# A change to a kernel

A Trainium2 kernel in raw Bass. Each change is traced through the code before it is run; then its result is given, and at the end why.

## The inputs

From the reference program:

~~~python
kernel_name = 'mk_gnn_resnorm_d2_gnn_r32_b1bfe8'
~~~

The reference program's inputs, by name, type and shape:

~~~text
x: float32 [3125, 16]
src: int32 [100000]
dst: int32 [100000]
edge_attr_16: float32 [100000, 16]
L0_gnn_W_msg: float32 [16, 256]
L0_gnn_b_msg: float32 [256]
L0_gnn_W_attn: float32 [16, 256]
L0_gnn_b_attn: float32 [256]
L1_gnn_eps1: float32 []
L1_gnn_w1a: float32 [16, 16]
L1_gnn_b1a: float32 [16]
L1_gnn_w1b: float32 [16, 16]
L1_gnn_b1b: float32 [16]
L1_gnn_eps2: float32 []
L1_gnn_w2a: float32 [16, 16]
L1_gnn_b2a: float32 [16]
L1_gnn_w2b: float32 [16, 16]
L1_gnn_b2b: float32 [16]
~~~

## The kernel

This version passes the check below. Parts that the changes do not touch are left out, as marked.

~~~python
from contextlib import ExitStack
import concourse.bass as bass
from concourse import mybir
F32 = mybir.dt.float32
BF16 = mybir.dt.bfloat16
FP16 = mybir.dt.float16
I32 = mybir.dt.int32
ALU = mybir.AluOpType
ACT = mybir.ActivationFunctionType
AX = mybir.AxisListType
P = 128
N = 3125
E = 100000
F = 16
C = F * F
NT = -(-N // P)
NP = NT * P
G = 8
GROUPS = (E + N * (G - 1)) // G
T = -(-GROUPS // (3 * P)) * 3
S = T * P
ROW = 102
KROWS = 100
SR = 256
SROWS = -(-E // SR)
STEPS = -(-(T + NT) // 4) * 4
WIN = 20
NW = NP // WIN
WG = 8
CW = WIN * NT
EU = 3
UNITS = -(-E // (EU * P))
ET = UNITS * EU
LOOPS = ((E // G) // (3 * P) + 1, T // 3)
JOINS = ((E // G // P + NT + 3) // 4, STEPS // 4)
CH = 3 * P
BIG = 1.0e30
FAR = 3.0e38
FLAG = N
PREP = 8
PP = 125
PC = E // PP // PREP
EPS = 1e-5
EXACT = 256
BLOCKS = [(n0, min(512, NP - n0)) for n0 in range(0, NP, 512)]
NB = len(BLOCKS)
assert GROUPS <= S and PP * PC * PREP == E and NW % WG == 0 and NW * WIN == NP
def ge(eng, sema, value):
    if not isinstance(value, int) or value > 0:
        eng.wait_ge(sema, value)
def program(nc, x, src, dst, ef, w_msg, b_msg, w_att, b_att, gin, out):
    with ExitStack() as ctx:
        def sem(name):
            return ctx.enter_context(nc.semaphore(name))
        def sb(name, shape, dt, at=ctx):
            return at.enter_context(nc.sbuf_tensor(name, shape, dt))
        def dram(name, shape, dt):
            return nc.dram_tensor(name, shape, dt).ap()
# ... lines 59 to 66 left out
        fence_d = dram("fence_d", (S + 1,), BF16)
        left_d = dram("left_d", (NW, P, CW), BF16)
        extra_d = dram("extra_d", (3 * F, NP), F32)
        group_sums = dram("group_sums", (T, P, 3 * C), F32)
        bank = [ctx.enter_context(nc.psum_tensor(f"bank{i}", [P, 512], F32)) for i in range(8)]
# ... lines 72 to 74 left out
        iotaf = sb("iotaf", [P, P], F32)
        iota_key = sb("iota_key", [P, CW], FP16)
        iota_lo = sb("iota_lo", [P, P], FP16)
        ones_row = sb("ones_row", [1, P], F32)
        w500 = sb("w500", [P, NW], F32)
        wst = sb("wst", [KROWS, 2 * C], BF16)
        own_t = sb("own_t", [P, T], F32)
# ... lines 82 to 84 left out
        step_w128 = sb("step_w128", [P, STEPS], F32)
        win_unit = sb("win_unit", [1, NW + 1], I32)
        kb = sb("kb", [P, ET], F32)
        lo = sb("lo", [P, ET], BF16)
# ... lines 89 to 108 left out
        rl_i = sb("rl_i", [1, SROWS], I32, search)
        rl_f = sb("rl_f", [1, max(SROWS, 3 * (NW + 1) + 2)], F32, search)
        rl_b = sb("rl_b", [P, SROWS], F32, search)
        less = sb("less", [P, NT, SROWS], BF16, search)
# ... lines 113 to 169 left out
        st2 = sb("st2", [P, NT], F32, level2)
        level2.close()
        levels.close()
        levelx = ExitStack()
        x_sb = sb("x_sb", [P, NT, F], F32, levelx)
        sum0 = sb("sum0", [P, NT, F], F32, levelx)
        square0 = sb("square0", [P, NT, F], F32, levelx)
        levelx.close()
        ginx = ExitStack()
        cnt = sb("cnt", [P, NT, NP], BF16, ginx)
        hot_lo = sb("hot_lo", [P, EU, P], BF16, ginx)
        hot_sq = sb("hot_sq", [P, EU - 1, P], BF16, ginx)
        minus_lo = sb("minus_lo", [P, ET], F32, ginx)
        hot_key = sb("hot_key", [P, EU, CW], BF16, ginx)
        one_col = sb("one_col", [P, 1], F32, ginx)
        zero_b = sb("zero_b", [P, CW], BF16, ginx)
        xs = sb("xs", [P, NT, 3, F], BF16, ginx)
        xr = sb("xr", [P, NT, F], F32, ginx)
        xt = sb("xt", [F, 2, 512], F32, ginx)
        agg = sb("agg", [3 * F, 2, 512], F32, ginx)
        ut = sb("ut", [F, 2, 512], F32, ginx)
        gw = sb("gw", [3 * F, 2, F], F32, ginx)
        gwe = sb("gwe", [F, 2, F], F32, ginx)
        gb = sb("gb", [F, 2, F], F32, ginx)
        gba = sb("gba", [F, 2], F32, ginx)
        gbb = sb("gbb", [1, 2, F], F32, ginx)
        geps = sb("geps", [F, 2], F32, ginx)
        left = sb("left", [P, CW], BF16, ginx)
        left_any = sb("left_any", [P, CW], BF16, ginx)
        left_p = sb("left_p", [P, 1], F32, ginx)
        left_1 = sb("left_1", [1, 1], F32, ginx)
        flag = sb("flag", [1, 1], I32, ginx)
        left_sums = sb("left_sums", [3 * F, WIN], F32, ginx)
        extra = sb("extra", [3 * F, 512], F32, ginx)
        hn = sb("hn", [P, NT, F], F32, ginx)
        hn2 = sb("hn2", [P, NT, F], F32, ginx)
        ginx.close()
        (const_ready, pool_step, dve_step, in_x, in_last, in_src, pad_out, last_ready, last_bcast, rows_found, search_in,
         start_ready, start_turned, start_kept, start_out, row_in, row_ready, row_out, nm_in, nm_turned, scatter_ready,
         scattered, table_in, carry_ready, carry_turned, carry_scanned, carry_back, owner_ready, owner_out, owner_in,
         fence_ready, fence_out, owners_turned, tables_ready, w_in, w_split, w_out, wk_ready, wk_bcast, er_in, er_ready,
         er_turned, fill_ready, rows_high, rows_resid, rows_mid, rows_done, x_out, pre_fill, flag_done, tr_done, eft_done,
         mm_done, p1, p2, p3, exp_done, p5, sum_done, mtr_done, mev_done, sev_done, fence_in, scan_done, back_done, scans_ready, mc_done,
         mtb_done, sub_done, wexp_done, wmul_done, own_done, node_ps, node_add, ln_var, ln_sd, x1_ready, hot_ready,
         hot_used, win_ps, win_ev, gin_in, xs_ready, conv_ps, conv_ev, xt_ps, xt_ev, hid_ps, hid_ev, map2, lsm_e, lsm_s,
         lsm_l, y_ready, out_done, zero_ready, x_zero, lo_ready, sq_done, left_ready, left_or, left_out, left_past, any_ready, any_turned, flag_ready, zeros_out,
         left_in, left_ps, left_kept, sums_out, extra_in, agg_ready) = [sem(n) for n in (
             "const_ready pool_step dve_step in_x in_last in_src pad_out last_ready last_bcast rows_found search_in "
             "start_ready start_turned start_kept start_out row_in row_ready row_out nm_in nm_turned scatter_ready "
             "scattered table_in carry_ready carry_turned carry_scanned carry_back owner_ready owner_out owner_in "
             "fence_ready fence_out owners_turned tables_ready w_in w_split w_out wk_ready wk_bcast er_in er_ready "
             "er_turned fill_ready rows_high rows_resid rows_mid rows_done x_out pre_fill flag_done tr_done eft_done "
             "mm_done p1 p2 p3 exp_done p5 sum_done mtr_done mev_done sev_done fence_in scan_done back_done scans_ready mc_done "
             "mtb_done sub_done wexp_done wmul_done own_done node_ps node_add ln_var ln_sd x1_ready hot_ready "
             "hot_used win_ps win_ev gin_in xs_ready conv_ps conv_ev xt_ps xt_ev hid_ps hid_ev map2 lsm_e lsm_s "
             "lsm_l y_ready out_done zero_ready x_zero lo_ready sq_done left_ready left_or left_out left_past any_ready any_turned flag_ready zeros_out left_in left_ps left_kept sums_out extra_in agg_ready").split()]
        ef_ld = [sem(f"ef_ld{i}") for i in range(2)]
        rows_out = [sem(f"rows_out{i}") for i in range(2)]
        blk_in = [sem(f"blk_in{i}") for i in range(3)]
        h_in = [sem(f"h_in{i}") for i in range(3)]
        spill_out = [sem(f"spill_out{i}") for i in range(3)]
        md_in = [sem(f"md_in{i}") for i in range(4)]
        def loops(eng):
            return eng.value_load(counts[0:1, 0:1], min_val=LOOPS[0] - 3, max_val=LOOPS[1] - 3) + 3
        def joins(eng):
            return eng.value_load(counts[0:1, 1:2], min_val=JOINS[0] - 3, max_val=JOINS[1] - 3) + 3
        def dense_windows(eng):
            return eng.value_load(counts[0:1, 2:3], min_val=0, max_val=NW - 1) + 1
        def window_units(engine, v):
            return nc.values_load_multi_w_load_instructions(win_unit[0:1, bass.ds(WG * v, WG + 1)], [engine], min_val=0,
                                                            max_val=UNITS - 1)[1]
        block = ctx.enter_context(nc.Block())
        @block.sync
        def _(sp):
            sp.wait_ge(const_ready, 4)
            with nc.allow_non_contiguous_dma(reason="the last destination of each search row"):
                sp.dma_start(rl_i[0:1, 0:SROWS - 1],
                             dst[0:(SROWS - 1) * SR].rearrange("(a r c) -> a r c", a=1, c=SR)[:, :, SR - 1]).then_inc(in_last, 16)
            last = E - (SROWS - 1) * SR
            sp.dma_start(dst_rows[0:SROWS - 1, :], dst[0:(SROWS - 1) * SR].rearrange("(r c) -> r c", c=SR)).then_inc(pad_out, 16)
            sp.dma_start(dst_rows[SROWS - 1:SROWS, 0:last], dst[(SROWS - 1) * SR:E].rearrange("(a c) -> a c", a=1)).then_inc(pad_out, 16)
            sp.dma_start(dst_rows[SROWS - 1:SROWS, last:SR], pads_i[0:1, 0:SR - last]).then_inc(pad_out, 16)
            sp.dma_start(x_table[0:N, :], x).then_inc(x_out, 16)
            sp.dma_start(x_table[FLAG:FLAG + N, :].rearrange("(p r) f -> p (r f)", p=PP), ones_t[:, :]).then_inc(x_out, 16)
            sp.dma_start(group_table.rearrange("(t p) k -> t (p k)", p=P), pads[0:T, 0:4 * P]).then_inc(x_out, 16)
            sp.dma_start(edge_rows[E:E + G, :].rearrange("(a e) r -> a (e r)", a=1),
                         pads[0:1, 0:G * ROW // 2].bitcast(BF16)).then_inc(x_out, 16)
            sp.wait_ge(start_kept, 1)
            sp.dma_start(start_row_d[0:NP].rearrange("(t p) -> t p", p=P), start_t[:, :]).then_inc(start_out, 16)
            sp.dma_start(start_row_d[NP:NP + 8].rearrange("(a p) -> a p", a=1), pad_end[0:1, :]).then_inc(start_out, 16)
            sp.wait_ge(start_out, 32)
            sp.dma_start(r_a[0:1, :], start_row_d.rearrange("(a p) -> a p", a=1)).then_inc(row_in, 16)
            sp.dma_start(r_b[0:1, :], start_row_d[1:NP + 1].rearrange("(a p) -> a p", a=1)).then_inc(row_in, 16)
            sp.wait_ge(row_ready, 1)
            sp.dma_start(g0_row_d.rearrange("(a p) -> a p", a=1), r_g[0:1, :]).then_inc(row_out, 16)
            sp.dma_start(slot_row_d.rearrange("(a p) -> a p", a=1), r_c[0:1, :]).then_inc(row_out, 16)
            sp.wait_ge(row_out, 32)
            sp.dma_start(nm4[:, 0, :], g0_row_d.rearrange("(t p) -> t p", p=P)).then_inc(nm_in, 16)
            sp.dma_start(nm4[:, 1, :], slot_row_d.rearrange("(t p) -> t p", p=P)).then_inc(nm_in, 16)
            sp.dma_start(nm4[:, 2, :], start_row_d[1:NP + 1].rearrange("(t p) -> t p", p=P)).then_inc(nm_in, 16)
            sp.dma_start(nm4[:, 3, :], start_row_d[0:NP].rearrange("(t p) -> t p", p=P)).then_inc(nm_in, 16)
# ... lines 271 to 280 left out
            def spill(t, b):
                sp.wait_ge(sev_done, t + 1)
                sp.dma_start(group_sums[bass.ds(t, 1)].rearrange("a p c -> p (a c)"), spb[:, b, :]).then_inc(spill_out[b], 16)
            for t in range(3):
                spill(t, t)
            n3 = loops(sp)
            with sp.Fori(1, n3) as i:
                for b in range(3):
                    spill(3 * i + b, b)
# ... lines 290 to 294 left out
            def load(k, b):
                ge(sp, node_ps, k - 3)
                sp.nop(nofuse=True)
                tile = sp.value_load(step_tile[0:1, bass.ds(k, 1)], min_val=0, max_val=T - 1)
                sp.dma_start(md[:, b, :], group_sums[bass.ds(tile, 1)].rearrange("a p c -> p (a c)")).then_inc(md_in[b], 16)
            for k in range(4):
                load(k, k)
            with sp.Fori(1, joins(sp)) as i:
                for b in range(4):
                    load(4 * i + b, b)
            sp.wait_ge(x_zero, 1)
            sp.dma_start(x_sb[:, 0:NT - 1, :], x[0:(NT - 1) * P, :].rearrange("(t p) f -> p t f", p=P)).then_inc(in_x, 16)
            sp.dma_start(x_sb[0:N - (NT - 1) * P, NT - 1, :], x[(NT - 1) * P:N, :]).then_inc(in_x, 16)
            sp.wait_ge(x1_ready, 1)
            for c in range(2):
# ... lines 310 to 313 left out
                sp.dma_start(gb[:, c, :], wb).then_inc(gin_in, 16)
                with nc.allow_non_contiguous_dma(reason="a bias of 16, one on each partition"):
                    sp.dma_start(gba[:, c:c + 1], ba.rearrange("(f a) -> f a", a=1)).then_inc(gin_in, 16)
                sp.dma_start(gbb[0:1, c, :], bb.rearrange("(a f) -> a f", a=1)).then_inc(gin_in, 16)
                sp.dma_start(geps[:, c:c + 1], eps.rearrange("(a f) -> a f", a=1).to_broadcast([F, 1])).then_inc(gin_in, 16)
            hw = dense_windows(sp)
            with sp.Fori(0, hw) as w:
                sp.wait_ge(left_ready, w + 1)
                sp.nop(nofuse=True)
                sp.dma_start(left_d[bass.ds(w, 1)].rearrange("a p c -> p (a c)"), left[:, :]).then_inc(left_out, 16)
            sp.wait_ge(flag_ready, 1)
            some = sp.value_load(flag[0:1, 0:1], min_val=0, max_val=1)
            with sp.If(some == 1):
                sp.wait_ge(left_out, 16 * hw + 16)
                sp.nop(nofuse=True)
                for k in range(NP // 200):
                    sp.dma_start(extra_d[:, k * 200:(k + 1) * 200], zero_b[0:3 * F, 0:400].bitcast(F32)).then_inc(zeros_out, 16)
                sp.wait_ge(zeros_out, 16 * (NP // 200))
                for c in range(2):
                    with sp.Fori(0, hw) as w:
                        sp.dma_start(left[:, :], left_d[bass.ds(w, 1)].rearrange("a p c -> p (a c)")).then_inc(left_in, 16)
                        sp.wait_ge(left_kept, hw * c + w + 1)
                        sp.nop(nofuse=True)
                        sp.dma_start(extra_d[:, bass.ds(w * WIN, WIN)], left_sums[:, :]).then_inc(sums_out, 16)
                        sp.wait_ge(sums_out, (hw * c + w) * 16 + 16)
                        sp.nop(nofuse=True)
                    for q, (n0, n) in enumerate(BLOCKS):
                        ge(sp, agg_ready, c * NB + q)
                        sp.dma_start(extra[:, 0:n], extra_d[:, n0:n0 + n]).then_inc(extra_in, 16)
            sp.wait_ge(y_ready, 1)
            sp.dma_start(out[0:(NT - 1) * P, :].rearrange("(t p) f -> p t f", p=P), hn[:, 0:NT - 1, :]).then_inc(out_done, 16)
            sp.dma_start(out[(NT - 1) * P:N, :], hn[0:N - (NT - 1) * P, NT - 1, :]).then_inc(out_done, 16)
            sp.wait_ge(out_done, 32)
        @block.gpsimd
        def _(pool):
            done = [0]
            def link(ins):
                done[0] += 1
                ins.then_inc(pool_step, 1)
                pool.wait_ge(pool_step, done[0])
            def iota(t, pattern, channel=0):
                link(pool.iota(t, pattern, base=0, channel_multiplier=channel, allow_small_or_imprecise_dtypes=True))
# ... lines 356 to 361 left out
            iota(iotaf[:, :], [[1, P]])
            iota(iota_key[:, :], [[1, CW]])
            iota(iota_lo[:, :], [[1, P]])
            iota(node_id[:, :], [[P, NT]], 1)
            iota(w500[:, :], [[CW, NW]])
            for m in (identf, identb):
                link(pool.memset(m[:, :], 0.0))
                link(pool.affine_select(out=m[:, :], in_=m[:, :], compare_op=ALU.not_equal, fill=1.0, base=0,
                                        pattern=[[-1, P]], channel_multiplier=1))
            pool.sem_inc(const_ready, 4)
            pool.memset(rows[:, :, :, 96:99], 1.0).then_inc(pre_fill, 1)
            pool.memset(rows[:, :, :, 99:100], 0.0).then_inc(pre_fill, 1)
# ... lines 374 to 387 left out
            link(pool.memset(er[:, 1, :, :], -4 * NP))
            pool.sem_inc(fill_ready, 3)
            pool.wait_ge(scatter_ready, 1)
            pool.wait_ge(x_out, 64)
            for t in range(NT):
                pool.indirect_dma_start(group_table, bass.IndirectOffsetOnAxis(ap=slot_i[:, t:t + 1], axis=0),
                                        pay[:, t, :], None, bounds_check=S - 1, oob_is_err=False).then_inc(scattered, 16)
            pool.wait_ge(tables_ready, 1)
            base = done[0]
            def fetch(t, b):
                ge(pool, tr_done, t - 2)
                pool.nop(nofuse=True)
                pool.tensor_copy(estc[:, b:b + 1], est_i[:, bass.ds(t, 1)]).then_inc(pool_step, 1)
                pool.wait_ge(pool_step, base + 1 if isinstance(t, int) and t == 0 else base + 2 * t)
                pool.nop(nofuse=True)
                pool.indirect_dma_start(blk[:, b, :, :].rearrange("p g r -> p (g r)"), None, edge_rows,
                                        bass.IndirectOffsetOnAxis(ap=estc[:, b:b + 1], axis=0)).then_inc(blk_in[b], 16)
            def gather(t, b, i):
                pool.wait_ge(blk_in[b], 16 * (i + 1))
                ge(pool, h_in[b], 16 * G * i)
                ge(pool, p1, G * (t - 2))
                pool.nop(nofuse=True)
                srcs = blk[:, b, :, :].rearrange("p g r -> p (g r)").bitcast(I32)\
                    .rearrange("p (g r) -> p g r", g=G)[:, :, KROWS // 2]
                pool.tensor_tensor(idxi[:, b, :], srcs, empty[:, bass.ds(t * G, G)], ALU.add).then_inc(pool_step, 1)
                pool.wait_ge(pool_step, base + 2 * t + 3)
                pool.nop(nofuse=True)
                for j in range(G):
                    pool.indirect_dma_start(hb[:, b, j, :], None, x_table,
# ... lines 417 to 420 left out
            for t in range(3):
                fetch(t + 1, (t + 1) % 3)
                gather(t, t, 0)
            with pool.Fori(1, n3) as i:
                for b in range(3):
                    fetch(3 * i + b + 1, (b + 1) % 3)
# ... lines 427 to 429 left out
            pool.nop(nofuse=True)
            pool.memset(x_sb[:, :, :], 0.0).then_inc(x_zero, 1)
        @block.tensor
        def _(pe):
# ... lines 434 to 460 left out
            def turn(t, b):
                pe.wait_ge(flag_done, t + 1)
                ge(pe, eft_done, t)
                for j in range(G):
                    mm = pe.transpose(turned[0:KROWS, j * P:(j + 1) * P], blk[:, b, j, 0:KROWS], identb[:, :])
                mm.then_inc(tr_done, 1)
            def message(t, b, j):
                if j == 0:
                    pe.wait_ge(eft_done, t + 1)
                ge(pe, p1, G * t + j - 3)
                pe.matmul(bank[j % 4][:, :], eft[:, b, j, :], wst[:, :], start=True, stop=True).then_inc(mm_done, 1)
            def total(t, b, j):
                if j == 0:
                    ge(pe, sev_done, t)
                if j % 4 == 0:
                    pe.wait_ge(p5, 2 * t + j // 4 + 1)
                mm = pe.matmul(bank[5][:, :], identf[:, :], em[:, b, j, :, :].rearrange("p a c -> p (a c)"),
                               start=(j == 0), stop=(j == G - 1))
                if j == G - 1:
                    mm.then_inc(sum_done, 1)
            def turn_max(t, b):
                pe.wait_ge(p2, 4 * t + 4)
                ge(pe, mev_done, t)
                for h in range(2):
                    mm = pe.transpose(bank[6][:, h * P:(h + 1) * P], spb[:, b, h * P:(h + 1) * P], identf[:, :])
                mm.then_inc(mtr_done, 1)
            def step(t, b, before=3, left=3):
                def totals(*slots):
                    for j in slots:
                        if before >= 2:
                            total(t - 2, (b + 1) % 3, j)
# ... lines 492 to 525 left out
            def turn_back(k, b):
                pe.wait_ge(mc_done, k + 1)
                ge(pe, sub_done, k - 3)
                for h in range(2):
                    mm = pe.transpose(bank[b][:, h * P:(h + 1) * P], mc[:, b, h, :], identf[:, :])
                mm.then_inc(mtb_done, 1)
            def to_nodes(k, b):
                pe.wait_ge(wmul_done, k + 1)
                ge(pe, node_add, k - 3)
                pe.matmul(bank[4 + b][:, :], own_hot[:, b, :], md[:, b, C:3 * C], start=True, stop=True).then_inc(node_ps, 1)
            def join(k, b, more=True):
                if more:
                    turn_back(k + 2, (b + 2) % 4)
                to_nodes(k, b)
# ... lines 540 to 546 left out
            for b in range(4):
                join(4 * n4 - 4 + b, b, b < 2)
            pe.wait_ge(zero_ready, 1)
            def windows(v):
                units = window_units(mybir.EngineType.PE, v)
                for b in range(WG):
                    w = WG * v + b
                    ge(pe, win_ev, w - 3)
                    ge(pe, left_past, w - 3)
                    pe.nop(nofuse=True)
                    pe.matmul(bank[b % 4][:, 0:CW], zero_b[:, 0:P], zero_b[:, :], start=True, stop=False)
                    with pe.Fori(units[b], units[b + 1] + 1) as i:
                        for q in range(EU):
                            if q == 1:
                                pe.wait_ge(lo_ready, i + w + 2)
                            pe.wait_ge(hot_ready, EU * (i + w) + q + 1)
                            pe.matmul(bank[b % 4][:, 0:CW], hot_lo[:, q, :], hot_key[:, q, :], start=False, stop=False).then_inc(hot_used, 1)
                    pe.matmul(bank[b % 4][:, 0:CW], zero_b[:, 0:P], zero_b[:, :], start=False, stop=True).then_inc(win_ps, 1)
            windows(0)
            with pe.Fori(1, NW // WG) as v:
                windows(v)
            pe.wait_ge(any_ready, 1)
            pe.transpose(bank[6][0:1, 0:P], left_p[:, :], identf[:, :]).then_inc(any_turned, 1)
            pe.wait_ge(flag_ready, 1)
            some = pe.value_load(flag[0:1, 0:1], min_val=0, max_val=1)
            def left_products(c):
                with pe.If(some == 1):
                    hw = dense_windows(pe)
                    with pe.Fori(0, hw) as w:
                        pe.wait_ge(left_in, (hw * c + w) * 16 + 16)
                        for h in range(NT):
                            mm = pe.matmul(bank[6][0:3 * F, 0:WIN], xs[:, h, :, :].rearrange("p a f -> p (a f)"),
                                           left[:, :].rearrange("p (n h) -> p h n", h=NT)[:, h, :], start=(h == 0), stop=(h == NT - 1))
                        mm.then_inc(left_ps, 1)
            pe.wait_ge(win_ev, NW)
            pe.wait_ge(gin_in, 16 * 16)
            def neighbours(c, q):
                k, (n0, n) = c * NB + q, BLOCKS[q]
                ge(pe, xt_ev, k - 1)
                for t in range(n0 // P, (n0 + n) // P):
                    mm = pe.transpose(bank[k % 2][0:F, t * P - n0:t * P - n0 + P], (x1, hn)[c][:, t, :], identf[:, :])
                mm.then_inc(xt_ps, 1)
                ge(pe, conv_ev, k - 1)
                for h in range(NT):
                    mm = pe.matmul(bank[2 + k % 2][0:3 * F, 0:n], xs[:, h, :, :].rearrange("p a f -> p (a f)"), cnt[:, h, n0:n0 + n],
                                   start=(h == 0), stop=(h == NT - 1))
                mm.then_inc(conv_ps, 1)
            def map_first(c, q):
                k, (n0, n) = c * NB + q, BLOCKS[q]
                pe.wait_ge(conv_ev, k + 1)
                pe.wait_ge(agg_ready, k + 1)
                pe.wait_ge(xt_ev, k + 1)
                ge(pe, hid_ev, k - 1)
                pe.matmul(bank[4 + k % 2][0:F, 0:n], gw[:, c, :], agg[:, k % 2, 0:n], start=True, stop=False)
                pe.matmul(bank[4 + k % 2][0:F, 0:n], gwe[:, c, :], xt[:, k % 2, 0:n], start=False, stop=True).then_inc(hid_ps, 1)
            def map_second(c, q):
                k, (n0, n) = c * NB + q, BLOCKS[q]
                pe.wait_ge(hid_ev, k + 1)
                for t in range(n0 // P, (n0 + n) // P):
                    pe.matmul(bank[7][:, t * F:(t + 1) * F], ut[:, k % 2, t * P - n0:(t + 1) * P - n0], gb[:, c, :], start=True, stop=False)
                    mm = pe.matmul(bank[7][:, t * F:(t + 1) * F], ones_row[0:1, :], gbb[0:1, c, :], start=False, stop=True)
                mm.then_inc(map2, 1)
# ... lines 609 to 619 left out
        def _(act):
# ... lines 621 to 662 left out
            def flags(t, b, i):
                act.wait_ge(blk_in[b], 16 * (i + 1))
                act.nop(nofuse=True)
                act.activation(blk[:, b, :, KROWS - 1], empty[:, bass.ds(t * G, G)], ACT.Copy).then_inc(flag_done, 1)
            def keep_turned(t, b):
                act.wait_ge(tr_done, t + 1)
                ge(act, mm_done, G * (t - 2))
                act.activation(eft[:, b, :, :].rearrange("p g e -> p (g e)"), turned[0:KROWS, :], ACT.Copy).then_inc(eft_done, 1)
            def exps(t, b):
                for q in range(2):
                    act.wait_ge(p3, 2 * t + q + 1)
                    act.activation(em[:, b, 4 * q:4 * q + 4, 0, :], em[:, b, 4 * q:4 * q + 4, 0, :], ACT.Exp).then_inc(exp_done, 1)
            def keep_max(t, b):
                act.wait_ge(mtr_done, t + 1)
                act.nop(nofuse=True)
                act.activation(mt[:, :, bass.ds(t * P, P)], bank[6][:, 0:2 * P].rearrange("p (h g) -> p h g", h=2),
                               ACT.Copy).then_inc(mev_done, 1)
            def keep_sums(t, b, i):
                act.wait_ge(sum_done, t + 1)
                ge(act, spill_out[b], 16 * i)
                act.activation(spb[:, b, C:3 * C], bank[5][:, :], ACT.Copy).then_inc(sev_done, 1)
            def step(t, b, i, before=3, left=3):
                if left >= 2:
                    keep_turned(t + 2, (b + 2) % 3)
                if before >= 1:
                    keep_max(t - 1, (b + 2) % 3)
                if before >= 2:
                    keep_sums(t - 2, (b + 1) % 3, i - 1 if b < 2 else i)
                exps(t, b)
                if left >= 3:
                    flags(t + 3, b, i + 1)
# ... lines 694 to 710 left out
            def maxima(k, b):
                ge(act, mtb_done, k - 3)
                act.nop(nofuse=True)
                tile = act.value_load(step_tile[0:1, bass.ds(k, 1)], min_val=0, max_val=T - 1)
                act.nop(nofuse=True)
                act.activation(mc[:, b, :, :], mt[:, :, bass.ds(tile * P, P)], ACT.Copy).then_inc(mc_done, 1)
            def factors(k, b):
                act.wait_ge(sub_done, k + 1)
                act.activation(md[:, b, 0:C], md[:, b, 0:C], ACT.Exp).then_inc(wexp_done, 1)
# ... lines 720 to 732 left out
            act.activation(st2[:, :], st1[:, :], ACT.Sqrt).then_inc(ln_sd, 1)
            act.wait_ge(zero_ready, 1)
            act.sem_inc(lo_ready, 1)
            def keep_counts(w, b):
                act.wait_ge(win_ps, w + 1)
                act.nop(nofuse=True)
                act.activation(cnt[:, :, bass.ds(w * WIN, WIN)],
                               bank[b][:, 0:CW].rearrange("p (n h) -> p h n", h=NT), ACT.Copy).then_inc(win_ev, 1)
            def windows(v, first=False):
                units = window_units(mybir.EngineType.Activation, v)
                for b in range(WG):
                    w = WG * v + b
                    with act.Fori(units[b], units[b + 1] + 1) as i:
                        act.wait_ge(lo_ready, i + w + 1)
                        act.nop(nofuse=True)
                        for q in range(1, EU):
                            act.activation(hot_sq[:, q - 1, :], iota_lo[:, :], ACT.Square,
                                           bias=minus_lo[:, bass.ds(EU * i + q, 1)]).then_inc(sq_done, 1)
                        act.wait_ge(sq_done, (EU - 1) * (i + w + 1))
                        act.wait_ge(hot_used, EU * (i + w + 1))
                        act.activation(hot_lo[:, 1:EU, :], hot_sq[:, :, :], ACT.Relu, bias=one_col[:, :], scale=-1.0).then_inc(lo_ready, 1)
                    if b >= 1 or not first:
                        keep_counts(w - 1, (b + 3) % 4)
# ... lines 756 to 775 left out
            act.wait_ge(lsm_e, 2)
            act.activation(st2[:, :], st1[:, :], ACT.Ln).then_inc(lsm_l, 1)
            act.wait_ge(ln_var, 2)
            act.activation(st2[:, :], st1[:, :], ACT.Sqrt).then_inc(ln_sd, 1)
        @block.vector
        def _(dve):
            done = [0]
            def link(ins):
                done[0] += 1
                ins.then_inc(dve_step, 1)
                dve.wait_ge(dve_step, done[0])
# ... lines 787 to 796 left out
            def split_rows(c):
                b = c % 2
                dve.wait_ge(rows_high, c + 1)
                ge(dve, rows_mid, c)
                ge(dve, rows_done, 2 * c)
                dve.tensor_tensor(resid[:, :, :], ef_in[:, b, :, :], rows[:, b, :, 0:F], ALU.subtract).then_inc(rows_resid, 1)
                dve.tensor_copy(rows[:, b, :, :].rearrange("p e r -> p (e r)").bitcast(I32)
                                .rearrange("p (e r) -> p e r", e=PC)[:, :, KROWS // 2], src_i[:, c, :]).then_inc(rows_done, 1)
                dve.wait_ge(rows_mid, c + 1)
                dve.tensor_tensor(rows[:, b, :, 5 * F:6 * F], resid[:, :, :], rows[:, b, :, 3 * F:4 * F],
                                  ALU.subtract).then_inc(rows_done, 1)
            for c in range(3):
                split_rows(c)
# ... lines 810 to 845 left out
            link(dve.tensor_tensor(win_unit[:, :], wq, wt, ALU.subtract))
            link(dve.tensor_tensor(r_g[:, :], r_g[:, :], r_b[:, :], ALU.subtract))
            dve.tensor_tensor(r_c[:, :], r_c[:, :], r_g[:, :], ALU.add).then_inc(row_ready, 1)
            split_rows(4)
# ... lines 850 to 856 left out
            link(dve.tensor_copy(step_win[:, :], kwin[:, :]))
            link(dve.tensor_tensor(kst[:, :], kst[:, :], kwin[:, :], ALU.subtract))
            link(dve.tensor_scalar(step_tile[:, :], kst[:, :], last_tile[:, 0:1], None, ALU.min))
            dve.tensor_scalar(kwin[:, :], kwin[:, :], float(P), None, ALU.mult).then_inc(wk_ready, 1)
# ... lines 861 to 868 left out
            link(dve.tensor_copy(wh[:, 0, :], wf[:, :]))
            link(dve.tensor_tensor(wf[:, :], wf[:, :], wh[:, 0, :], ALU.subtract))
            link(dve.tensor_copy(wh[:, 1, :], wf[:, :]))
            dve.tensor_tensor(wh[:, 2, :], wf[:, :], wh[:, 1, :], ALU.subtract).then_inc(w_split, 1)
            dve.wait_ge(er_in, 96)
            link(dve.tensor_scalar(eh[:, :, :], er[:, 0, :, :], 7, None, ALU.arith_shift_right))
# ... lines 875 to 898 left out
            link(dve.tensor_copy(own_t[:, :], gm[:, 0, :]))
            link(dve.tensor_tensor(gid[:, :], gid[:, :], gm[:, 3, :], ALU.subtract))
            link(dve.scalar_tensor_tensor(out=estf[:, :], in0=gid[:, :], scalar=float(G), in1=gm[:, 1, :], op0=ALU.mult, op1=ALU.add))
            link(dve.memset(est_i[:, T:T + 1], 0))
# ... lines 903 to 915 left out
            for c in range(2):
                dve.wait_ge(rows_out[c], 16 * PREP // 2)
            dve.sem_inc(tables_ready, 1)
            n3 = loops(dve)
            n4 = joins(dve)
            with dve.Fori(n3, T // 3 + 1) as i:
                for h in range(2):
                    dve.tensor_scalar(mt[:, h, bass.ds((i - 1) * CH, CH)], w500[:, 0:1].to_broadcast([P, CH]), 0.0, -BIG,
                                      ALU.mult, ALU.add)
            def scores(t, b, i):
                dve.wait_ge(h_in[b], 16 * G * (i + 1))
                ge(dve, sum_done, t - 2)
                for j in range(G):
                    dve.wait_ge(mm_done, G * t + j + 1)
                    dve.tensor_tensor(em[:, b, j, :, :].rearrange("p a (i o) -> p a i o", i=F),
                                      bank[j % 4][:, :].rearrange("p (a i o) -> p a i o", a=2, i=F),
                                      hb[:, b, j, :].unsqueeze(1).unsqueeze(3).to_broadcast([P, 2, F, F]),
                                      ALU.mult).then_inc(p1, 1)
            def weigh(t, b, q):
                dve.wait_ge(exp_done, 2 * t + q + 1)
                dve.tensor_tensor(em[:, b, 4 * q:4 * q + 4, 1, :], em[:, b, 4 * q:4 * q + 4, 1, :],
                                  em[:, b, 4 * q:4 * q + 4, 0, :], ALU.mult).then_inc(p5, 1)
            def step(t, b, i, before=3):
# ... lines 939 to 951 left out
                for q in range(2):
                    dve.tensor_tensor(em[:, b, 4 * q:4 * q + 4, 0, :], em[:, b, 4 * q:4 * q + 4, 0, :],
                                      spb[:, b, 0:C].unsqueeze(1).to_broadcast([P, 4, C]), ALU.subtract).then_inc(p3, 1)
            for t in range(3):
                step(t, t, 0, t)
            with dve.Fori(1, n3) as i:
                for b in range(3):
                    step(3 * i + b, b, i)
# ... lines 960 to 963 left out
            for h in range(2):
                dve.tensor_tensor_scan(mt[:, h, 0:CH], fence[:, 0:CH], mt[:, h, 0:CH], 0.0, ALU.add, ALU.max).then_inc(scan_done, 1)
            with dve.Fori(1, n3) as i:
                for h in range(2):
                    dve.wait_ge(scan_done, 2 * i + h - 1)
                    dve.nop(nofuse=True)
                    part = mt[:, h, bass.ds(i * CH, CH)]
                    dve.tensor_tensor_scan(part, fence[:, bass.ds(i * CH, CH)], part, mt[:, h, bass.ds(i * CH - 1, 1)],
                                           ALU.add, ALU.max).then_inc(scan_done, 1)
            dve.wait_ge(scan_done, 2 * n3)
            dve.nop(nofuse=True)
            for h in range(2):
                dve.tensor_tensor_scan(mt[:, h, ::-1], fence[:, S:0:-1], mt[:, h, ::-1], 0.0, ALU.add, ALU.max).then_inc(back_done, 1)
            dve.wait_ge(back_done, 2)
            dve.sem_inc(scans_ready, 1)
            link(dve.memset(acc[:, :, :], 0.0))
            def tile_factors(k, b, i):
                tile = dve.value_load(step_tile[0:1, bass.ds(k, 1)], min_val=0, max_val=T - 1)
                ge(dve, node_ps, k - 3)
                dve.nop(nofuse=True)
                dve.tensor_scalar(own_hot[:, b, :], iotaf[:, :], step_w128[:, bass.ds(k, 1)], own_t[:, bass.ds(tile, 1)],
                                  ALU.add, ALU.is_equal).then_inc(own_done, 1)
                dve.wait_ge(md_in[b], 16 * (i + 1))
                dve.wait_ge(mtb_done, k + 1)
                dve.tensor_tensor(md[:, b, 0:C], md[:, b, 0:C], bank[b][:, 0:C], ALU.subtract).then_inc(sub_done, 1)
            def scale(k, b):
                dve.wait_ge(wexp_done, k + 1)
                dve.wait_ge(own_done, k + 1)
                sums = md[:, b, C:3 * C].rearrange("p (a c) -> p a c", a=2)
                dve.tensor_tensor(sums, sums, md[:, b, 0:C].unsqueeze(1).to_broadcast([P, 2, C]), ALU.mult).then_inc(wmul_done, 1)
            def add_nodes(k, b):
                win = dve.value_load(step_win[0:1, bass.ds(k, 1)], min_val=0, max_val=NT)
                dve.wait_ge(node_ps, k + 1)
                ge(dve, node_add, k)
                dve.nop(nofuse=True)
                node = acc[:, bass.ds(win, 1), :].rearrange("p a c -> p (a c)")
                dve.tensor_tensor(node, node, bank[4 + b][:, :], ALU.add).then_inc(node_add, 1)
            def join(k, b, i):
                tile_factors(k, b, i)
                if not isinstance(k, int) or k >= 1:
                    scale(k - 1, (b + 3) % 4)
                if not isinstance(k, int) or k >= 2:
                    add_nodes(k - 2, (b + 2) % 4)
            for k in range(4):
                join(k, k, 0)
            with dve.Fori(1, n4) as i:
                for b in range(4):
                    join(4 * i + b, b, i)
            scale(4 * n4 - 1, 3)
            for b in (2, 3):
                add_nodes(4 * n4 - 4 + b, b)
            dve.wait_ge(node_add, 4 * n4)
            den = acc[:, 0:NT, 0:C]
            num = acc[:, 0:NT, C:2 * C]
            link(dve.tensor_scalar(den, den, 0.5, None, ALU.max))
            link(dve.reciprocal(den, den))
            link(dve.tensor_tensor(num, num, den, ALU.mult))
            link(dve.tensor_reduce(sum0[:, :, :], num.rearrange("p t (i o) -> p t o i", i=F), AX.X, ALU.add))
            dve.wait_ge(in_x, 32)
            link(dve.tensor_tensor(sum0[:, :, :], sum0[:, :, :], x_sb[:, :, :], ALU.add))
            def layernorm(result, v, square, n, ready):
                link(dve.tensor_reduce(st1[:, :], v[:, :, :], AX.X, ALU.add))
                link(dve.tensor_scalar(st1[:, :], st1[:, :], 1.0 / F, None, ALU.mult))
                link(dve.tensor_tensor(v[:, :, :], v[:, :, :], st1[:, :].unsqueeze(2).to_broadcast([P, NT, F]), ALU.subtract))
                link(dve.tensor_tensor(square[:, :, :], v[:, :, :], v[:, :, :], ALU.mult))
                link(dve.tensor_reduce(st1[:, :], square[:, :, :], AX.X, ALU.add))
                link(dve.tensor_scalar(st1[:, :], st1[:, :], 1.0 / F, EPS, ALU.mult, ALU.add))
                dve.sem_inc(ln_var, 1)
                dve.wait_ge(ln_sd, n)
                link(dve.reciprocal(st2[:, :], st2[:, :]))
                link(dve.tensor_tensor(result[:, :, :], v[:, :, :], st2[:, :].unsqueeze(2).to_broadcast([P, NT, F]), ALU.mult))
                dve.sem_inc(ready, 1)
            layernorm(x1, sum0, square0, 1, x1_ready)
            link(dve.memset(one_col[:, :], 1.0))
            link(dve.tensor_scalar(minus_lo[:, :], lo[:, :], -1.0, None, ALU.mult))
            link(dve.memset(left_any[:, :], 0.0))
            dve.memset(zero_b[:, :], 0.0).then_inc(zero_ready, 1)
            dve.sem_inc(hot_used, EU)
            dve.sem_inc(left_out, 16)
            hw = dense_windows(dve)
            def keep_left(w, b):
                with dve.If(w < hw):
                    dve.wait_ge(win_ev, w + 1)
                    dve.wait_ge(left_out, w * 16 + 16)
                    dve.wait_ge(left_or, w)
                    dve.nop(nofuse=True)
                    dve.tensor_tensor(left[:, :].rearrange("p (n h) -> p n h", h=NT),
                                      bank[b][:, 0:CW].rearrange("p (n h) -> p n h", h=NT),
                                      cnt[:, :, bass.ds(w * WIN, WIN)].rearrange("p h n -> p n h"), ALU.subtract).then_inc(left_ready, 1)
                    dve.wait_ge(left_ready, w + 1)
                    dve.scalar_tensor_tensor(out=left_any[:, :], in0=left[:, :], scalar=0.0, in1=left_any[:, :],
                                             op0=ALU.not_equal, op1=ALU.max).then_inc(left_or, 1)
                dve.sem_inc(left_past, 1)
            def windows(v, first=False):
                units = window_units(mybir.EngineType.DVE, v)
                for b in range(WG):
                    w = WG * v + b
                    with dve.Fori(units[b], units[b + 1] + 1) as i:
                        for q in range(EU):
                            dve.wait_ge(hot_used, EU * (i + w) + q + 1)
                            dve.nop(nofuse=True)
                            if q == 0:
                                dve.tensor_scalar(hot_lo[:, 0, :], iota_lo[:, :], minus_lo[:, bass.ds(EU * i, 1)], 0.0,
                                                  ALU.add, ALU.is_equal)
                            dve.tensor_scalar(hot_key[:, q, :], iota_key[:, :], w500[:, bass.ds(w, 1)],
                                              kb[:, bass.ds(EU * i + q, 1)], ALU.add, ALU.is_equal).then_inc(hot_ready, 1)
                    if b >= 1 or not first:
                        keep_left(w - 1, (b + 3) % 4)
            windows(0, True)
            with dve.Fori(1, NW // WG) as v:
                windows(v)
            keep_left(NW - 1, 3)
            dve.wait_ge(left_or, hw)
            dve.tensor_reduce(left_p[:, :], left_any[:, :], AX.X, ALU.max).then_inc(any_ready, 1)
            dve.wait_ge(any_turned, 1)
            link(dve.tensor_reduce(left_1[:, :], bank[6][0:1, 0:P], AX.X, ALU.max))
            dve.tensor_copy(flag[:, :], left_1[:, :]).then_inc(flag_ready, 1)
            dve.wait_ge(flag_ready, 1)
            some = dve.value_load(flag[0:1, 0:1], min_val=0, max_val=1)
            def add_left(c):
                with dve.If(some == 1):
                    with dve.Fori(0, hw) as w:
                        dve.wait_ge(left_ps, hw * c + w + 1)
                        dve.tensor_copy(left_sums[:, :], bank[6][0:3 * F, 0:WIN]).then_inc(left_kept, 1)
                    for q, (n0, n) in enumerate(BLOCKS):
                        k = c * NB + q
                        dve.wait_ge(conv_ev, k + 1)
                        dve.wait_ge(extra_in, 16 * (k + 1))
                        dve.tensor_tensor(agg[:, k % 2, 0:n], agg[:, k % 2, 0:n], extra[:, 0:n], ALU.add).then_inc(agg_ready, 1)
                with dve.If(some == 0):
                    dve.sem_inc(agg_ready, NB)
            dve.wait_ge(win_ev, NW)
            dve.wait_ge(gin_in, 16 * 16)
            link(dve.tensor_scalar(geps[:, :], geps[:, :], 1.0, None, ALU.add))
            for c in range(2):
                link(dve.tensor_scalar(gwe[:, c, :], gwe[:, c, :], geps[:, c:c + 1], None, ALU.mult))
            hps = bank[7][:, 0:NT * F].rearrange("p (t f) -> p t f", f=F)
            for c, feat in enumerate((x1, hn)):
                link(dve.tensor_copy(xs[:, :, 0, :], feat[:, :, :]))
                link(dve.tensor_tensor(xr[:, :, :], feat[:, :, :], xs[:, :, 0, :], ALU.subtract))
                link(dve.tensor_copy(xs[:, :, 1, :], xr[:, :, :]))
                dve.tensor_tensor(xs[:, :, 2, :], xr[:, :, :], xs[:, :, 1, :], ALU.subtract).then_inc(xs_ready, 1)
                add_left(c)
                dve.wait_ge(map2, (c + 1) * NB)
                if c == 0:
                    link(dve.tensor_scalar(hn[:, :, :], hps, 0.0, None, ALU.max))
            link(dve.tensor_copy(hn2[:, :, :], hps))
            link(dve.tensor_reduce(st1[:, :], hn2[:, :, :], AX.X, ALU.max))
            dve.tensor_tensor(hn2[:, :, :], hn2[:, :, :], st1[:, :].unsqueeze(2).to_broadcast([P, NT, F]),
                              ALU.subtract).then_inc(lsm_e, 1)
            dve.wait_ge(lsm_s, 1)
            dve.tensor_reduce(st1[:, :], hn[:, :, :], AX.X, ALU.add).then_inc(lsm_e, 1)
            dve.wait_ge(lsm_l, 1)
            link(dve.tensor_tensor(hn2[:, :, :], hn2[:, :, :], st2[:, :].unsqueeze(2).to_broadcast([P, NT, F]), ALU.subtract))
            link(dve.tensor_tensor(hn2[:, :, :], hn2[:, :, :], x1[:, :, :], ALU.add))
            layernorm(hn, hn2, hn, 2, y_ready)
def kernel(**inputs):
    import numpy as np
    import concourse.bacc as bacc
    from concourse.bass_utils import run_bass_kernel_spmd
    nc = bacc.Bacc("TRN2", target_bir_lowering=False, num_devices=1)
    arrays, a = {}, {}
    for name, value in inputs.items():
# ... lines 1127 to 1130 left out
        a[name] = nc.dram_tensor(f"in_{name}", v.shape, mybir.dt.from_np(v.dtype), kind="ExternalInput").ap()
    out = nc.dram_tensor("out_0", (N, F), F32, kind="ExternalOutput").ap()
# ... lines 1133 to 1138 left out
~~~

## The check

Each version is built for the chip and then run in the instruction-level simulator with its race detector on. The run must end, and the outputs must be finite and agree with the reference within bounds. A version can fail by a data race, a semaphore race, a deadlock, NaN or inf, wrong values, a read of memory that it has not written, or a refusal by the build. The simulator fills memory that was never written with NaN and refuses most reads of bytes that still belong to an earlier tile.

## Change 1, to the kernel above

~~~diff
--- before.py
+++ after.py
@@ -1054,8 +1054,7 @@
                     dve.scalar_tensor_tensor(out=left_any[:, :], in0=left[:, :], scalar=0.0, in1=left_any[:, :],
                                              op0=ALU.not_equal, op1=ALU.max).then_inc(left_or, 1)
                 dve.sem_inc(left_past, 1)
-            def windows(v, first=False):
-                units = window_units(mybir.EngineType.DVE, v)
+            def windows(v, units, dense):
                 for b in range(WG):
                     w = WG * v + b
                     with dve.Fori(units[b], units[b + 1] + 1) as i:
@@ -1067,12 +1066,15 @@
                                                   ALU.add, ALU.is_equal)
                             dve.tensor_scalar(hot_key[:, q, :], iota_key[:, :], w500[:, bass.ds(w, 1)],
                                               kb[:, bass.ds(EU * i + q, 1)], ALU.add, ALU.is_equal).then_inc(hot_ready, 1)
-                    if b >= 1 or not first:
-                        keep_left(w - 1, (b + 3) % 4)
-            windows(0, True)
-            with dve.Fori(1, NW // WG) as v:
-                windows(v)
-            keep_left(NW - 1, 3)
+                    if dense:
+                        keep_left(w, b % 4)
+            with dve.Fori(0, NW // WG) as v:
+                units = window_units(mybir.EngineType.DVE, v)
+                with dve.If(WG * v >= hw):
+                    dve.sem_inc(left_past, WG)
+                    windows(v, units, False)
+                with dve.If(WG * v < hw):
+                    windows(v, units, True)
             dve.wait_ge(left_or, hw)
             dve.tensor_reduce(left_p[:, :], left_any[:, :], AX.X, ALU.max).then_inc(any_ready, 1)
             dve.wait_ge(any_turned, 1)
~~~

### Trace

1. Hunk by hunk.
 - Hunk 1 gives the DVE `windows` the signature `(v, units, dense)`; `window_units` moves out to its caller.
 - Hunk 2a replaces `keep_left(w - 1, (b + 3) % 4)`, guarded by `b >= 1 or not first`, with `keep_left(w, b % 4)`, guarded by `dense`. It touches `left`, `left_any`, `cnt`, banks 0 to 3, `win_ev`, `left_out`, `left_ready`, `left_or` and `left_past`.
 - Hunk 2b replaces `windows(0, True)`, the loop from 1 and the trailing `keep_left(NW - 1, 3)` with a loop from 0. Two `If` blocks split groups at `WG * v >= hw`; the sparse one does `sem_inc(left_past, WG)` first.

2. Sizes: NT = 25, NP = 3200, NW = 160, WG = 8, so 20 groups; CW = 500. A unit is EU * P = 384 edges and UNITS = 261. 100000 edges over 3125 nodes is 32 a node, so a window of 20 nodes holds about 640 edges on average, or 1.67 units. The loop `Fori(units[b], units[b + 1] + 1)` includes both end units, so the trips over all windows number about 261 + 159 = 420, or 2.6 a window.

3. Bank index: `(b + 3) % 4` for w - 1 equals `b % 4` for w, because WG is a multiple of 4. PE writes window w into `bank[b % 4]`, and `keep_left(w, b % 4)` reads that same bank. The index is right.

4. Count of `left_past`. Old: one for each of 160 windows. New: a dense group runs `keep_left` 8 times, each ending in `dve.sem_inc(left_past, 1)` outside its inner `If`; a sparse group adds 8. Total 160 again. In a group that straddles hw, the inner `If(w < hw)` handles the rest.

5. Does the early bulk increment let PE overwrite a bank that DVE is still reading? With hw = 5, group 0 is dense. The last real read, w = 4, is followed by `dve.wait_ge(left_ready, w + 1)` before its `left_past` increment. Groups from v = 1 on read no bank on DVE, and PE's `ge(pe, win_ev, w - 3)` still holds it behind ACT's read. No overwrite comes from this.

6. Now the moved wait. `keep_left(w)` begins, for w < hw, with `dve.wait_ge(win_ev, w + 1)`. `win_ev` is raised only by ACT's `keep_counts(w)`. In ACT's `windows`, the call is `keep_counts(w - 1, (b + 3) % 4)` placed after the `Fori` of window w. So `win_ev` reaches 1 only after ACT finishes all trips of window 1. DVE now waits for it after window 0 and before producing anything for window 1. Can ACT complete window 1 without DVE?

7. Run by hand with about 640 edges a window: window 0 covers edges 0 to 639, units 0 to 1; window 1 covers 640 to 1279, units 1 to 3. With J = i + w, window 0 has J = 0, 1 and window 1 has J = 2, 3, 4.
 - Start: `dve.sem_inc(hot_used, EU)` gives 3; `act.sem_inc(lo_ready, 1)` gives 1.
 - Window 0: DVE posts 6 `hot_ready`; PE consumes 6, so `hot_used` = 9; ACT does two `Relu`s, so `lo_ready` = 3. PE's q = 1 waits, `lo_ready` 2 and 3, are met. PE closes window 0 and `win_ps` = 1.
 - DVE enters `keep_left(0, 0)`. `dense_windows` returns a value of at least 0, plus 1, so hw >= 1, group 0 always takes the `WG * v < hw` branch and w = 0 always passes `w < hw`. DVE stops at `win_ev >= 1`.
 - ACT, window 1, i = 1, J = 2: `lo_ready >= 3` met; `sq_done >= 6` met; `hot_used >= 9` met. Its `Relu` makes `lo_ready` 4.
 - ACT, i = 2, J = 3: `lo_ready >= 4` met; squares take `sq_done` to 8; `hot_used >= 12` is needed, and it stands at 9.
 - PE, window 1, i = 1, q = 0: `pe.wait_ge(hot_ready, 7)`, with `hot_ready` at 6. DVE alone posts it, from window 1's loop.

8. The cycle: DVE waits for ACT's `keep_counts(0)`; ACT waits for PE's `hot_used`; PE waits for DVE's `hot_ready`. Could the seed of 3 in `hot_used` break it? It buys ACT exactly one trip ahead of DVE, so only a window 1 of a single trip would pass. The average of 2.6 trips makes a single one unlikely: the window would have to lie within one unit of 384 edges. Even then `keep_left(1)` asks the same of window 2, if hw > 1.

9. Did the old order avoid this? There `keep_left(w - 1)` came after DVE's loop for window w, so DVE had already posted every `hot_ready` that PE and ACT needed to reach `keep_counts(w - 1)`. The lag by one window matched ACT's lag; the edit removes it on DVE only. The part of ACT after its `windows` body is left out, but it comes after that body in program order, and the body is printed whole.

10. Can any other engine release one of the three? `win_ev` appears as an increment only in `keep_counts`, `hot_ready` only in DVE's loop, and `hot_used` in PE's matmuls plus the DVE seed. SP waits on `left_ready` and Pool has ended its work. Each engine runs its own instruction stream, per the Trainium skill's architecture overview, so none of the three skips its wait.

11. Remaining places. `window_units(..., v)` with a register v was already used for v >= 1; v = 0 gives `win_unit[0:9]`, in bounds. `units` is loaded before both `If` blocks. The comparisons `WG * v >= hw` and `< hw` exclude each other, so no group runs twice. No buffer or operand changes. At the end `dve.wait_ge(left_or, hw)` matches hw increments.

12. Forecast: a hang at the first dense window, with DVE in `keep_left(0)`, ACT at the second trip of window 1 and PE at that window's first `hot_ready`. It holds on every schedule once window 1 spans two units, which the edge count makes close to sure. No race or wrong value precedes it. The remaining doubt is a destination layout that confines the following windows to one unit each.

Verdict before the run: it deadlocks (chance of passing: 4 in 100).

### Result

The version deadlocked.

~~~text
DeadlockException: Deadlock detected!
simulate(): machine quiescent with 8 timeline(s) still parked — deadlock:
  Core 0: DVE waits for ACT, ACT waits for PE, PE waits for DVE.
  The program has branches, so an instruction said to be still to come may never run.
  Core 0: DVE is stuck at I-7965 (FusedRegOps, just before kernel.py:1050): win_ev (Sem180) is 0 and must be >= 1. ACT I-4194 (Activation, kernel.py:739) would add 1, but comes 4 instructions after I-4187, where ACT is stuck; 15 more instructions would add to it.
  Core 0: ACT is stuck at I-4187 (Activation, kernel.py:753): hot_used (Sem178) is 69 and must be >= 72. PE I-1934 (Matmult, kernel.py:563) would add 1, but PE is stuck at it; 44 more instructions would add to it.
  Core 0: PE is stuck at I-1934 (Matmult, kernel.py:563): hot_ready (Sem177) is 66 and must be >= 67. DVE I-6296 (TensorScalarPtr, kernel.py:1067) adds 1 on each pass of its loop, and DVE is stuck in that loop at I-7965; 47 more instructions would add to it.
  Core 0: SP is stuck at I-354 (EventSemaphore, just before kernel.py:323): left_ready (Sem199) is 0 and must be >= 1. DVE I-6779 (TensorTensor, kernel.py:1050) would add 1, but comes 3 instructions after I-7965, where DVE is stuck; 7 more instructions would add to it.
  Core 0: PL is stuck at I-7535 (EventSemaphore, just after kernel.py:431): barrier_Pool_Activation_PE_DVE_SP_gather (Sem96) is 0 and must be >= 4. ACT I-7526 (Drain
~~~

## Trying a fix

Step 8 found this cycle. In the message, DVE misses `win_ev` 1, ACT misses `hot_used` 72 at 69 (the seed 3 plus 66), and PE misses `hot_ready` 67 at 66. Hunk 2a's `keep_left(w, b % 4)` set it off; the patch brings back the one-window lag.

~~~diff
--- before.py
+++ after.py
@@ -1055,5 +1055,5 @@
                                              op0=ALU.not_equal, op1=ALU.max).then_inc(left_or, 1)
                 dve.sem_inc(left_past, 1)
-            def windows(v, units, dense):
+            def windows(v, units, dense, first=False):
                 for b in range(WG):
                     w = WG * v + b
@@ -1067,13 +1067,15 @@
                             dve.tensor_scalar(hot_key[:, q, :], iota_key[:, :], w500[:, bass.ds(w, 1)],
                                               kb[:, bass.ds(EU * i + q, 1)], ALU.add, ALU.is_equal).then_inc(hot_ready, 1)
-                    if dense:
-                        keep_left(w, b % 4)
-            with dve.Fori(0, NW // WG) as v:
+                    if dense and (b >= 1 or not first):
+                        keep_left(w - 1, (b + 3) % 4)
+            windows(0, window_units(mybir.EngineType.DVE, 0), True, True)
+            with dve.Fori(1, NW // WG) as v:
                 units = window_units(mybir.EngineType.DVE, v)
-                with dve.If(WG * v >= hw):
+                with dve.If(WG * v >= hw + 1):
                     dve.sem_inc(left_past, WG)
                     windows(v, units, False)
-                with dve.If(WG * v < hw):
+                with dve.If(WG * v < hw + 1):
                     windows(v, units, True)
+            keep_left(NW - 1, 3)
             dve.wait_ge(left_or, hw)
             dve.tensor_reduce(left_p[:, :], left_any[:, :], AX.X, ALU.max).then_inc(any_ready, 1)
~~~

DVE again posts window w's `hot_ready` before waiting for `keep_counts(w - 1)`, so the cycle is gone. A lagged group v covers windows 8v - 1 to 8v + 6, hence the bound `hw + 1`; if hw = 8, group 1 still keeps window 7. `left_past` totals 7 + 19 * 8 + 1 = 160. The bulk increment follows every real read. The remaining risk is a build limit on the third copy of the window code, which seems small. Chance of passing: 92 in 100.

The patched version passed the check.

The run confirms that the restored lag ends the ring; it was not run on a chip. The patch cures the fault and adds no order beyond the passing kernel's. It gives up hunk 2a's same-window call and the single loop from 0, but keeps the sparse groups. When hw is a multiple of 8 below 160, one more group counts as dense. The result does not show how many groups took the sparse branch.

## Why change 1 failed

A wait may stand only where the engine that satisfies it needs, up to that increment, nothing that the waiting engine posts after the wait, directly or through another engine. The rule comes from the code, and the message shows it. In the passing kernel `keep_left(w - 1, ...)` came after window w's loop, matching ACT's lag. A chip would hang too: engines run independent streams joined only by semaphores.

The trace in hindsight. The cause was found, in steps 6 to 8. Step 7's example has false numbers: "window 0 covers edges 0 to 639, units 0 to 1" should be 22 trips, units 0 to 21. Hence "with `hot_ready` at 6" is 66, "it stands at 9" is 69, and the need of 12 is 72. The average of 640 edges did not hold for window 0.

Step 7's "window 1 covers 640 to 1279, units 1 to 3" is false too: window 1 starts at unit 21, so its first J is 22, and the `lo_ready` and `sq_done` counts shift with it.

The doubt in steps 8 and 12, a window 1 of one trip, is settled: ACT finished one trip of window 1 and stuck in its second. Step 12's three stopping places match the message, and the patched version's pass bears out step 9's account of the one-window lag.

To carry over. When a consumer call moves from one iteration behind to the current iteration, check whether the semaphore it waits on is raised by an engine that still lags one iteration and needs this engine's next outputs before that increment, directly or through another engine. Count how far any seeded increments let that engine run ahead.
